# A change to a kernel

A Trainium2 kernel in Tile for eight cores. Each change is traced through the code before it is run; then its result is given, and at the end why.

## The reference

~~~python
import numpy as np
import jax
import jax.numpy as jnp
def _softmax(x, axis=-1):
    return jax.nn.softmax(x, axis=axis)
def _gelu(x):
    return jax.nn.gelu(x, approximate=True)
def _silu(x):
    return jax.nn.silu(x)
def _sigmoid(x):
    return jax.nn.sigmoid(x)
def _layernorm(x, axis=-1, eps=1e-05):
    m = jnp.mean(x, axis=axis, keepdims=True)
    v = jnp.var(x, axis=axis, keepdims=True)
    return (x - m) / jnp.sqrt(v + eps)
def _scatter_add(tgt, idx, src, axis=0):
    return tgt.at[idx].add(src)
def _segment_sum(src, seg, n):
    return jax.ops.segment_sum(src, seg, n)
kernel_name = 'mk_seq_postln_d1_jaxref_r4_e8eba2'
def setup_float32(seed: int=0):
    np.random.seed(seed)
    _w = jnp.asarray
    def _L0_attn_setup():
        import jax, jax.numpy as jnp
        import numpy as np
        B, N, D, BS = (2, 1024, 512, 64)
        def rms_norm(x):
            eps = jnp.asarray(jnp.finfo(x.dtype).eps, x.dtype)
            return x * jax.lax.rsqrt(jnp.mean(x * x, axis=-1, keepdims=True) + eps)
        def la_kernel(q, k, v, bs):
            b, n, d = q.shape
            T = n // bs
            qc = q.reshape(b, T, bs, d).transpose(1, 0, 2, 3)
            kc = k.reshape(b, T, bs, d).transpose(1, 0, 2, 3)
            vc = v.reshape(b, T, bs, d).transpose(1, 0, 2, 3)
            mask = jnp.tril(jnp.ones((bs, bs), q.dtype))
            def step(kv, qkv):
                qt, kt, vt = qkv
                s = jnp.einsum('bid,bjd->bij', qt, kt) * mask
                ot = jnp.einsum('bij,bjd->bid', s, vt) + jnp.einsum('bid,bde->bie', qt, kv)
                kv = kv + jnp.einsum('bjd,bje->bde', kt, vt)
                return (kv, ot)
            kv0 = jnp.zeros((b, d, d), q.dtype)
            _, o = jax.lax.scan(step, kv0, (qc, kc, vc))
            return o.transpose(1, 0, 2, 3).reshape(b, n, d)
        key = jax.random.key(0)
        ks = jax.random.split(key, 6)
        scale = 0.02
        x = jax.random.normal(ks[0], (B, N, D), jnp.float32)
        Wq = jax.random.normal(ks[1], (D, D), jnp.float32) * scale
        Wk = jax.random.normal(ks[2], (D, D), jnp.float32) * scale
        Wv = jax.random.normal(ks[3], (D, D), jnp.float32) * scale
        Wg = jax.random.normal(ks[4], (D, D), jnp.float32) * scale
        Wp = jax.random.normal(ks[5], (D, D), jnp.float32) * scale
        return {'x': x, 'Wq': Wq, 'Wk': Wk, 'Wv': Wv, 'Wg': Wg, 'Wp': Wp}
    _L0_attn_in = _L0_attn_setup()
    def _L0_ffn_setup():
        import jax, jax.numpy as jnp
        import numpy as np
        D_MODEL = 512
        D_EXPERT = 2048
        EPS = 1e-08
        def ternary_quant(w):
            scale = jnp.mean(jnp.abs(w)) + EPS
            q = jnp.clip(jnp.round(w / scale), -1.0, 1.0) * scale
            return w + jax.lax.stop_gradient(q - w)
        key = jax.random.key(0)
        k_x, k_up, k_gate, k_down = jax.random.split(key, 4)
        std_in = 1.0 / np.sqrt(D_MODEL)
        std_exp = 1.0 / np.sqrt(D_EXPERT)
        return {'x': jax.random.normal(k_x, (4, 512, D_MODEL), dtype=jnp.float32), 'W_up': jax.random.normal(k_up, (D_EXPERT, D_MODEL), dtype=jnp.float32) * std_in, 'W_gate': jax.random.normal(k_gate, (D_EXPERT, D_MODEL), dtype=jnp.float32) * std_in, 'W_down': jax.random.normal(k_down, (D_MODEL, D_EXPERT), dtype=jnp.float32) * std_exp}
    _L0_ffn_in = _L0_ffn_setup()
    _d = {'L0_attn_x': _L0_attn_in['x'], 'L0_attn_Wq': _L0_attn_in['Wq'], 'L0_attn_Wk': _L0_attn_in['Wk'], 'L0_attn_Wv': _L0_attn_in['Wv'], 'L0_attn_Wg': _L0_attn_in['Wg'], 'L0_attn_Wp': _L0_attn_in['Wp'], 'L0_ffn_W_up': _L0_ffn_in['W_up'], 'L0_ffn_W_gate': _L0_ffn_in['W_gate'], 'L0_ffn_W_down': _L0_ffn_in['W_down']}
    _x0 = _d['L0_attn_x']
    _d['L0_attn_x'] = jax.random.normal(jax.random.fold_in(jax.random.key(0), 1), (1, 4096, 512), dtype=_x0.dtype)
    del _x0
    return _d
def reference_float32(L0_attn_x, L0_attn_Wq, L0_attn_Wk, L0_attn_Wv, L0_attn_Wg, L0_attn_Wp, L0_ffn_W_up, L0_ffn_W_gate, L0_ffn_W_down):
    def _L0_attn_ref(x, Wq, Wk, Wv, Wg, Wp):
        import jax, jax.numpy as jnp
        import numpy as np
        B, N, D, BS = (2, 1024, 512, 64)
        def rms_norm(x):
            eps = jnp.asarray(jnp.finfo(x.dtype).eps, x.dtype)
            return x * jax.lax.rsqrt(jnp.mean(x * x, axis=-1, keepdims=True) + eps)
        def la_kernel(q, k, v, bs):
            b, n, d = q.shape
            T = n // bs
            qc = q.reshape(b, T, bs, d).transpose(1, 0, 2, 3)
            kc = k.reshape(b, T, bs, d).transpose(1, 0, 2, 3)
            vc = v.reshape(b, T, bs, d).transpose(1, 0, 2, 3)
            mask = jnp.tril(jnp.ones((bs, bs), q.dtype))
            def step(kv, qkv):
                qt, kt, vt = qkv
                s = jnp.einsum('bid,bjd->bij', qt, kt) * mask
                ot = jnp.einsum('bij,bjd->bid', s, vt) + jnp.einsum('bid,bde->bie', qt, kv)
                kv = kv + jnp.einsum('bjd,bje->bde', kt, vt)
                return (kv, ot)
            kv0 = jnp.zeros((b, d, d), q.dtype)
            _, o = jax.lax.scan(step, kv0, (qc, kc, vc))
            return o.transpose(1, 0, 2, 3).reshape(b, n, d)
        xn = rms_norm(x)
        q = jax.nn.silu(jnp.einsum('bnd,od->bno', xn, Wq))
        k = jax.nn.silu(jnp.einsum('bnd,od->bno', xn, Wk))
        v = jax.nn.silu(jnp.einsum('bnd,od->bno', xn, Wv))
        g = jax.nn.sigmoid(jnp.einsum('bnd,od->bno', xn, Wg))
        o = la_kernel(q, k, v, BS) * g
        return jnp.einsum('bnd,od->bno', o, Wp)
    def _L0_ffn_ref(x, W_up, W_gate, W_down):
        import jax, jax.numpy as jnp
        import numpy as np
        D_MODEL = 512
        D_EXPERT = 2048
        EPS = 1e-08
        def ternary_quant(w):
            scale = jnp.mean(jnp.abs(w)) + EPS
            q = jnp.clip(jnp.round(w / scale), -1.0, 1.0) * scale
            return w + jax.lax.stop_gradient(q - w)
        wu = ternary_quant(W_up)
        wg = ternary_quant(W_gate)
        wd = ternary_quant(W_down)
        up = jnp.einsum('bsd,ed->bse', x, wu)
        gate = jnp.einsum('bsd,ed->bse', x, wg)
        hidden = jax.nn.silu(up) * gate
        return jnp.einsum('bse,de->bsd', hidden, wd)
    x = L0_attn_x
    x = _layernorm(x + _L0_attn_ref(x, L0_attn_Wq, L0_attn_Wk, L0_attn_Wv, L0_attn_Wg, L0_attn_Wp), axis=-1)
    x = _layernorm(x + _L0_ffn_ref(x, L0_ffn_W_up, L0_ffn_W_gate, L0_ffn_W_down), axis=-1)
    return x
_drawn_inputs = setup_float32
def setup_float32(seed=0):
    import zlib
    import numpy as np
    out = dict(_drawn_inputs(seed))
    spreads = {}
    factors = {}
    for name, (base, spread) in spreads.items():
        noise = np.random.default_rng([zlib.crc32(name.encode()), seed]).standard_normal(out[name].shape)
        drawn = base * np.exp(spread * noise) if base else spread * noise
        out[name] = jnp.asarray(drawn.astype(out[name].dtype))
    for name, factor in factors.items():
        out[name] = (out[name] * factor).astype(out[name].dtype)
    return out
def setup_inputs():
    return {k: jnp.asarray(v).astype(jnp.bfloat16) for k, v in setup_float32(0).items()}
def reference(**inputs):
    out = reference_float32(**{k: v.astype(jnp.float32) for k, v in inputs.items()})
    return jax.tree.map(lambda v: v.astype(jnp.bfloat16), out)
~~~

## The kernel

This version passes the check below.

~~~python
from contextlib import ExitStack
import concourse.bass as bass
import concourse.tile as tile
from concourse import mybir
from concourse.bass_isa import ReduceOp as RED
from concourse.libnrt import PhysicalAddress, get_dma_mask_from_physical, logical_to_physical_core_id
AF = mybir.ActivationFunctionType
ALU = mybir.AluOpType
AX = mybir.AxisListType
ET = mybir.EngineType
F32 = mybir.dt.float32
BF16 = mybir.dt.bfloat16
I32 = mybir.dt.int32
MESH = ("core_a", "core_b", "hbm")
GROUPS = [list(range(8))]
RMS_EPS = 1.1920928955078125e-07
LN_EPS = 1e-5
Q_EPS = 1e-8
MAGIC = float(0x5F3759DF)
def input_shard_spec():
    return {
        "L0_attn_x": (None, MESH, None),
        "L0_attn_Wg": (("core_a", "core_b"), "hbm"),
        "L0_attn_Wp": (("core_a", "core_b"), "hbm"),
        "L0_ffn_W_up": (MESH, None),
        "L0_ffn_W_gate": (MESH, None),
        "L0_ffn_W_down": (None, MESH),
    }
def kernel(tc, ins, outs):
    nc = tc.nc
    x_d = ins["L0_attn_x"]
    out_d = outs[0]
    P = 128
    H = 256
    with (
        tc.sbuf_pool(name="sb", bufs=1) as sb,
        tc.sbuf_pool(name="wk", bufs=2) as wk,
        tc.psum_pool(name="ptp", bufs=2) as ptp,
        tc.psum_pool(name="pmm", bufs=6) as pmm,
        tc.manual_schedule(engines={ET.PE, ET.Activation, ET.DVE, ET.SP, ET.Pool}),
        ExitStack() as stack,
    ):
        def S(shape, dt, name, tag=None):
            return sb.tile(shape, dt, name=name, tag=tag or name)
        def mm_tile():
            return pmm.tile([P, 512], F32, name="mm")
        def tp_tile():
            return ptp.tile([P, 1024], BF16, name="tp")
        xT = S([P, 4, 512], BF16, "xT")
        wT = {n: S([P, 4, 512], BF16, f"w{n}T") for n in "kvq"}
        gp_nat = S([P, 2, 256], BF16, "gp_nat")
        g_loc = S([P, 264], BF16, "g_loc")
        p_loc = S([P, 256], BF16, "p_loc")
        ugT = S([P, 2, 4, 256], BF16, "ugT")
        dT = S([P, 2, 512], BF16, "dT")
        x_sb = S([P, 4, 512], BF16, "x_sb")
        xv = x_d[0].rearrange("(t p) d -> p t d", p=P)
        nc.sync.dma_start(out=x_sb[:, 0:2, :], in_=xv[:, 0:2, :])
        for c in (0, H):
            nc.sync.dma_start_transpose(out=wT["k"][:, :, c : c + H], in_=ins["L0_attn_Wk"][c : c + H, :])
        nc.sync.dma_start_transpose(out=xT[:, :, H:512], in_=x_d[0][H:512, :])
        nc.sync.dma_start_transpose(out=wT["v"][:, :, 0:H], in_=ins["L0_attn_Wv"][0:H, :])
        nc.sync.dma_start(out=x_sb[:, 2:4, :], in_=xv[:, 2:4, :])
        nc.sync.dma_start_transpose(out=wT["v"][:, :, H:512], in_=ins["L0_attn_Wv"][H:512, :])
        nc.sync.dma_start_transpose(out=wT["q"][:], in_=ins["L0_attn_Wq"][:, :])
        nc.sync.dma_start_transpose(out=ugT[:, 0], in_=ins["L0_ffn_W_up"][:, :])
        nc.sync.dma_start_transpose(out=ugT[:, 1], in_=ins["L0_ffn_W_gate"][:, :])
        nc.sync.dma_start_transpose(out=dT[:], in_=ins["L0_ffn_W_down"][:, :])
        warm = S([P, 512], BF16, "warm")
        nc.vector.memset(warm[:], 0.0)
        tiny = S([P, 1], F32, "tiny")
        nc.vector.memset(tiny[:], 1.0)
        tiny2 = S([P, 1], F32, "tiny2")
        nc.vector.memset(tiny2[:], 1.0)
        eps = S([P, 1], F32, "eps")
        nc.vector.memset(eps[:], LN_EPS)
        eps4 = S([P, 1], F32, "eps4")
        nc.vector.memset(eps4[:], 4.0 * LN_EPS)
        nc.scalar.activation(out=tiny[:], in_=tiny[:], func=AF.Silu)
        ident = S([P, P], BF16, "ident")
        nc.gpsimd.memset(ident[:], 1.0)
        nc.gpsimd.affine_select(out=ident[:], in_=ident[:], compare_op=ALU.is_equal, fill=0.0, base=0, pattern=[[1, P]], channel_multiplier=-1)
        ones = S([P, P], BF16, "ones")
        nc.vector.memset(ones[:], 1.0)
        cmask = S([P, 3 * P], BF16, "cmask")
        g_all = S([P, 8, 264], BF16, "g_all")
        p_all = S([P, 8, 2, P], BF16, "p_all")
        ug_loc = [S([P, 1024], BF16, f"ug_loc{i}") for i in range(2)]
        ug_all = [S([P, 8, 1024], BF16, f"ug_all{i}") for i in range(2)]
        dn_loc = S([P, 1024], BF16, "dn_loc")
        dn_all = S([P, 8, 1024], BF16, "dn_all")
        kv_loc = S([P, 2048], BF16, "kv_loc")
        kv_rcv = S([P, 2048], BF16, "kv_rcv")
        pf_loc = S([P, 2048], BF16, "pf_loc")
        pf_rcv = S([P, 2048], BF16, "pf_rcv")
        o_loc = [S([P, 512], BF16, f"o_loc{t}") for t in range(4)]
        o_rcv = [S([P, 7, 512], BF16, f"o_rcv{t}") for t in range(4)]
        nc.gpsimd.memset(cmask[:], 1.0)
        for b in (0, 2):
            nc.gpsimd.affine_select(out=cmask[:, b * P : (b + 1) * P], in_=cmask[:, b * P : (b + 1) * P], compare_op=ALU.is_ge, fill=0.0, base=0, pattern=[[1, P]], channel_multiplier=-1)
        nc.gpsimd.memset(pf_loc[:, 0:H], 0.0)
        def ln_mv(parts, mv=None):
            if mv is None:
                mv = wk.tile([P, 2], F32, name="mv")[:]
            st = wk.tile([P, len(parts), 6], F32, name="st", tag=f"st{len(parts)}")
            for j, z in enumerate(parts):
                nc.vector.bn_stats(out=st[:, j, :], in_=z)
            nc.vector.bn_aggr(out=mv, in_=st[:].rearrange("p a b -> p (a b)"))
            return mv
        def ln_rstd(mv, e):
            y = wk.tile([P, 1], F32, name="y")
            nc.scalar.activation(out=y[:], in_=mv[:, 1:2], func=AF.Abs_reciprocal_sqrt, bias=e[:])
            return y[:]
        def ln_nmr(mv, y):
            nb = wk.tile([P, 1], F32, name="nb")
            nc.vector.scalar_tensor_tensor(out=nb[:], in0=mv[:, 0:1], scalar=-1.0, in1=y, op0=ALU.mult, op1=ALU.mult)
            return nb
        def ln_dve(out, z, mv, y):
            nc.vector.tensor_scalar(out=out, in0=z, scalar1=mv[:, 0:1], scalar2=y, op0=ALU.subtract, op1=ALU.mult)
        def ln_act(out, z, nb, y):
            nc.scalar.activation(out=out, in_=z, func=AF.Identity, scale=y, bias=nb[:])
        def rsqrt2(y, var, e, t):
            w = wk.tile([P, 2], F32, name="rs_t")
            nc.vector.tensor_scalar(out=t, in0=var, scalar1=e, scalar2=None, op0=ALU.add)
            nc.vector.tensor_scalar(out=y.bitcast(I32), in0=t.bitcast(I32), scalar1=-0.5, scalar2=MAGIC, op0=ALU.mult, op1=ALU.add)
            for _ in range(2):
                nc.vector.tensor_tensor(out=w[:], in0=y, in1=y, op=ALU.mult)
                nc.vector.scalar_tensor_tensor(out=w[:], in0=w[:], scalar=-0.5, in1=t, op0=ALU.mult, op1=ALU.mult)
                nc.vector.scalar_tensor_tensor(out=y, in0=w[:], scalar=1.5, in1=y, op0=ALU.add, op1=ALU.mult)
        def tr4(dst_tile, srcs):
            for i, s in enumerate(srcs):
                nc.tensor.transpose(dst_tile[:, i * P : (i + 1) * P], s, ident[:])
        def evac(eng, out, in_):
            if eng == "a":
                nc.scalar.copy(out=out, in_=in_)
            else:
                nc.vector.tensor_copy(out=out, in_=in_)
        wps = mm_tile()
        def warm_up(n):
            for _ in range(n):
                nc.tensor.matmul(wps[:], lhsT=warm[:, 0:P], rhs=warm[:], start=True, stop=True)
        warm_up(5)
        ss = S([P, 4], F32, "ss")
        msq = S([P, 4], F32, "msq")
        rx = S([P, 4], F32, "rx")
        k_sb = S([P, 4, 512], BF16, "k_sb")
        v_sb = S([P, 4, 512], BF16, "v_sb")
        def x_sq(t):
            junk = wk.tile([P, 512], BF16, name="junk")
            nc.scalar.activation(out=junk[:], in_=x_sb[:, t, :], func=AF.Square, scale=512.0**-0.5, accum_out=ss[:, t : t + 1])
        def x_bn(t):
            st = wk.tile([P, 6], F32, name="st_x")
            mv = wk.tile([P, 2], F32, name="mv_x")
            nc.vector.bn_stats(out=st[:], in_=x_sb[:, t, :])
            nc.vector.bn_aggr(out=mv[:], in_=st[:])
            nc.vector.scalar_tensor_tensor(out=ss[:, t : t + 1], in0=mv[:, 0:1], scalar=mv[:, 0:1], in1=mv[:, 1:2], op0=ALU.mult, op1=ALU.add)
        def x_r(h):
            c = slice(2 * h, 2 * h + 2)
            rsqrt2(rx[:, c], ss[:, c], RMS_EPS, msq[:, c])
        dg = S([P, 512], BF16, "dg")
        rb = S([P, 512], BF16, "rb")
        xnT = S([P, 4, 512], BF16, "xnT")
        def x_rb(h):
            c = slice(h * H, (h + 1) * H)
            for t in (2 * h, 2 * h + 1):
                nc.vector.tensor_scalar(out=dg[:, t * P : (t + 1) * P], in0=ident[:], scalar1=rx[:, t : t + 1], scalar2=None, op0=ALU.mult)
            nc.gpsimd.partition_all_reduce(rb[:, c], dg[:, c], P, RED.add)
        def x_mul(h):
            c = slice(h * H, (h + 1) * H)
            for kd in range(4):
                nc.vector.tensor_tensor(out=xnT[:, kd, c], in0=xT[:, kd, c], in1=rb[:, c], op=ALU.mult)
        def silu(dst, t, ps):
            nc.scalar.activation(out=dst[:, t, :], in_=ps[:], func=AF.Silu, scale=rx[:, t : t + 1])
        def x_tr(t, n):
            for k in range(0, 4, n):
                tp = mm_tile()[:].bitcast(BF16) if t else tp_tile()
                for i in range(n):
                    nc.tensor.transpose(tp[:, i * P : (i + 1) * P], x_sb[:, t, (k + i) * P : (k + i + 1) * P], ident[:])
                nc.vector.tensor_copy(out=xT[:, k : k + n, t * P : (t + 1) * P], in_=tp[:, 0 : n * P].rearrange("p (k n) -> p k n", k=n))
        x_sq(0)
        x_sq(1)
        x_tr(0, 2)
        x_tr(1, 4)
        kp = [mm_tile() for _ in range(4)]
        def proj(nm, ps, t, lo, hi):
            for kd in range(4):
                nc.tensor.matmul(ps[:, lo:hi], lhsT=xT[:, kd, t * P : (t + 1) * P], rhs=wT[nm][:, kd, lo:hi], start=kd == 0, stop=kd == 3)
        for c in (0, H):
            for t in (0, 1):
                proj("k", kp[t], t, c, c + H)
        x_r(0)
        x_rb(0)
        for t in (2, 3):
            proj("k", kp[t], t, 0, 512)
        for t in (0, 1):
            silu(k_sb, t, kp[t])
        for i, n in enumerate("gp"):
            nc.scalar.dma_start(out=gp_nat[:, i, :], in_=ins[f"L0_attn_W{n}"][:, :])
        x_sq(2)
        x_bn(3)
        x_mul(0)
        x_r(1)
        x_rb(1)
        x_mul(1)
        vp = [mm_tile() for _ in range(4)]
        for t, c in ((0, 0), (1, 0), (2, 0), (0, H), (1, H), (3, 0), (2, H), (3, H)):
            proj("v", vp[t], t, c, c + H)
        for t in (0, 1):
            silu(v_sb, t, vp[t])
        for t in (2, 3):
            silu(k_sb, t, kp[t])
        for t in (2, 3):
            silu(v_sb, t, vp[t])
        kT = S([P, 4, 4, P], BF16, "kT", tag="wkT")
        nc.sync.dma_start_transpose(out=kT[:].rearrange("p t k n -> p (t k) n"), in_=k_sb[:].rearrange("p t d -> p (t d)"))
        gtp = tp_tile()
        tr4(gtp, [gp_nat[:, i, k * P : (k + 1) * P] for i in range(2) for k in range(2)])
        kva = S([P, 2048], BF16, "kva")
        def kv_half(h):
            for kd in range(4):
                ps = mm_tile()
                for t in (2 * h, 2 * h + 1):
                    nc.tensor.matmul(ps[:], lhsT=k_sb[:, t, kd * P : (kd + 1) * P], rhs=v_sb[:, t, :], start=t == 2 * h, stop=t == 2 * h + 1)
                sl = slice(kd * 512, (kd + 1) * 512)
                if h == 0:
                    nc.scalar.copy(out=kva[:, sl], in_=ps[:])
                else:
                    nc.vector.tensor_tensor(out=kv_loc[:, sl], in0=ps[:], in1=kva[:, sl], op=ALU.add)
        asum = S([P, 3], F32, "asum")
        junk_w = S([P, 2, 1024], BF16, "junk_w", tag="pf2")
        def abs_sum(i, w, on_act):
            out = asum[:, i : i + 1]
            w = w.rearrange("p a b -> p (a b)")
            if on_act:
                nc.scalar.activation(out=junk_w[:, i - 1], in_=w, func=AF.Abs, accum_out=out)
            else:
                nc.vector.tensor_reduce(out=out, in_=w, axis=AX.X, op=ALU.add, apply_absolute_value=True)
        nc.vector.memset(g_loc[:, 262:264], 0.0)
        nc.vector.tensor_copy(out=g_loc[:, 0:256], in_=gtp[:, 0:256])
        nc.vector.tensor_copy(out=p_loc[:], in_=gtp[:, 256:512])
        cc = stack.enter_context(tc.collective(
            replica_groups=GROUPS,
            shared_outs=[g_all[:], p_all[:], ug_all[0][:], ug_all[1][:], dn_all[:], kv_rcv[:], pf_rcv[:], *[o[:] for o in o_rcv]],
            sems=10,
        ))
        sem = list(cc.sems)
        def bcast(dst, src, s, **kw):
            inc = cc.remote_dma_broadcast_einops(dst, src, remote_sem=sem[s], **kw)
            cc.wait_inc(sem[s], inc, acquire=[dst])
        kv_half(0)
        kv_half(1)
        abs_sum(0, ugT[:, 0], False)
        abs_sum(1, ugT[:, 1], True)
        abs_sum(2, dT[:], True)
        bcast(kv_rcv[:], kv_loc[:], 1, rearrange="R p (S f) -> S p (R f)", sizes={"S": 8})
        nc.vector.tensor_copy(out=g_loc[:, 256:259], in_=asum[:])
        nc.vector.tensor_tensor(out=g_loc[:, 259:262], in0=asum[:], in1=g_loc[:, 256:259], op=ALU.subtract)
        bcast(g_all[:], g_loc[:], 0, repeat="R p f -> S p R f")
        p_inc = cc.remote_dma_broadcast_einops(p_all[:].rearrange("p r k o -> p r (k o)"), p_loc[:], remote_sem=sem[2], repeat="R p f -> S p R f")
        nc.gpsimd.tensor_scalar(out=tiny2[:], in0=tiny2[:], scalar1=1.0, scalar2=None, op0=ALU.mult)
        def tern(eng, dst, src, i):
            pos = wk.tile([P, 4, P], BF16, name="pos", tag=f"pos{eng is nc.gpsimd}")
            neg = wk.tile([P, 4, P], BF16, name="neg", tag=f"neg{eng is nc.gpsimd}")
            eng.tensor_scalar(out=pos[:], in0=src, scalar1=thr[:, i : i + 1], scalar2=None, op0=ALU.is_gt)
            eng.tensor_scalar(out=neg[:], in0=src, scalar1=nthr[:, i : i + 1], scalar2=None, op0=ALU.is_lt)
            eng.tensor_tensor(out=dst, in0=pos[:], in1=neg[:], op=ALU.subtract)
        qT = S([P, 4, 512], BF16, "qT")
        tg = S([P, 4, 512], BF16, "tg")
        def proj_t(i, ot):
            ps = mm_tile()
            for kd in range(4):
                w = wT["q"][:, kd, ot * P : (ot + 1) * P] if i == 0 else g_all[:, 2 * ot + kd // 2, (kd % 2) * P : (kd % 2 + 1) * P]
                nc.tensor.matmul(ps[:], lhsT=w, rhs=xnT[:, kd, :], start=kd == 0, stop=kd == 3)
            if i == 0:
                nc.scalar.activation(out=qT[:, ot, :], in_=ps[:], func=AF.Silu)
            else:
                nc.scalar.activation(out=tg[:, ot, :], in_=ps[:], func=AF.Tanh, scale=0.5)
        for ot in range(4):
            proj_t(0, ot)
        sps = [mm_tile(), mm_tile()]
        for kds in ((0, 1, 2), (3,)):
            for h in range(2):
                b = h * H
                for kd in kds:
                    nc.tensor.matmul(sps[h][:, 0:H], lhsT=kT[:, 2 * h, kd, :], rhs=qT[:, kd, b : b + H], start=kd == 0, stop=False)
                    nc.tensor.matmul(sps[h][:, H : H + P], lhsT=kT[:, 2 * h + 1, kd, :], rhs=qT[:, kd, b + P : b + H], start=False, stop=kd == 3)
        sh1 = S([P, 8, H], BF16, "sh1", tag="og0")
        sh2 = S([P, 8, H], BF16, "sh2", tag="wvT")
        kr = kv_rcv[:].rearrange("p (r f) -> p r f", r=8)
        pl = pf_loc[:].rearrange("p (r f) -> p r f", r=8)
        nc.vector.tensor_copy(out=sh1[:, 0], in_=kr[:, 0])
        nc.vector.tensor_tensor(out=sh1[:, 1:7], in0=kr[:, 1:7], in1=kr[:, 0:6], op=ALU.add)
        nc.vector.tensor_copy(out=pl[:, 1:3], in_=sh1[:, 0:2])
        nc.vector.tensor_tensor(out=sh2[:, 2:7], in0=sh1[:, 2:7], in1=sh1[:, 0:5], op=ALU.add)
        nc.vector.tensor_copy(out=pl[:, 3:5], in_=sh2[:, 2:4])
        nc.vector.tensor_tensor(out=pl[:, 5:6], in0=sh2[:, 4:5], in1=kr[:, 0:1], op=ALU.add)
        nc.vector.tensor_tensor(out=pl[:, 6:7], in0=sh2[:, 5:6], in1=sh1[:, 1:2], op=ALU.add)
        nc.vector.tensor_tensor(out=pl[:, 7:8], in0=sh2[:, 6:7], in1=sh2[:, 2:3], op=ALU.add)
        pf_inc = cc.remote_dma_broadcast_einops(pf_rcv[:], pf_loc[:], remote_sem=sem[2], rearrange="R p (S f) -> S p (R f)", sizes={"S": 8})
        cc.wait_inc(sem[2], p_inc + pf_inc, acquire=[pf_rcv[:], p_all[:]])
        sT = []
        for h in range(2):
            s = S([P, 3 * P], BF16, f"sT{h}")
            nc.vector.tensor_tensor(out=s[:], in0=sps[h][:, 0 : 3 * P], in1=cmask[:], op=ALU.mult)
            sT.append(s)
        for ot in range(3):
            proj_t(1, ot)
        sbp = mm_tile()
        nc.tensor.matmul(sbp[:, 0:48], lhsT=ones[:], rhs=g_all[:, :, 256:262], start=True, stop=True)
        ssw = S([P, 3], F32, "ssw")
        nc.vector.tensor_reduce(out=ssw[:], in_=sbp[:, 0:48].rearrange("p (r h c) -> p c r h", r=8, c=3), axis=AX.XY, op=ALU.add)
        scl = S([P, 3], F32, "scl")
        thr = S([P, 3], F32, "thr")
        nthr = S([P, 3], F32, "nthr")
        sgd = S([P, 1], F32, "sgd")
        nc.vector.tensor_scalar(out=scl[:], in0=ssw[:], scalar1=1.0 / 1048576.0, scalar2=Q_EPS, op0=ALU.mult, op1=ALU.add)
        nc.vector.tensor_scalar(out=thr[:], in0=scl[:], scalar1=0.5, scalar2=None, op0=ALU.mult)
        nc.vector.tensor_scalar(out=nthr[:], in0=scl[:], scalar1=-0.5, scalar2=None, op0=ALU.mult)
        nc.vector.tensor_tensor(out=sgd[:], in0=scl[:, 1:2], in1=scl[:, 2:3], op=ALU.mult)
        def ug_tern(eng, et):
            for i in range(2):
                tern(eng, ug_loc[et][:, i * 512 : (i + 1) * 512].rearrange("p (k e) -> p k e", k=4), ugT[:, i, :, et * P : (et + 1) * P], i)
            bcast(ug_all[et][:], ug_loc[et][:], 3 + et, repeat="R p f -> S p R f")
        ug_tern(nc.vector, 0)
        ug_tern(nc.gpsimd, 1)
        proj_t(1, 3)
        nc.scalar.activation(out=tiny[:], in_=tiny[:], func=AF.Abs_reciprocal_sqrt)
        og = S([P, 4, 512], BF16, "og", tag="kv_loc")
        pf2 = S([P, 2048], BF16, "pf2")
        po = {}
        def pv(h, *prs, e2s=(0, 1)):
            for pr in prs:
                if e2s[0] == 0:
                    po[h, pr] = mm_tile()
                ps = po[h, pr]
                for e2 in e2s:
                    et = 2 * pr + e2
                    c = e2 * H
                    nc.tensor.matmul(ps[:, c : c + H], lhsT=v_sb[:, 2 * h, et * P : (et + 1) * P], rhs=sT[h][:, 0:H], start=e2 == 0, stop=False)
                    nc.tensor.matmul(ps[:, c + P : c + H], lhsT=v_sb[:, 2 * h + 1, et * P : (et + 1) * P], rhs=sT[h][:, H : H + P], start=False, stop=False)
        def inter(h, pr):
            st = (pf_rcv, pf2)[h]
            ps = po[h, pr]
            for e2 in range(2):
                et = 2 * pr + e2
                c = e2 * H
                for kd in range(4):
                    nc.tensor.matmul(ps[:, c : c + H], lhsT=st[:, kd * 512 + et * P : kd * 512 + (et + 1) * P], rhs=qT[:, kd, h * H : (h + 1) * H], start=False, stop=e2 == 1 and kd == 3)
        def gate(h, pr):
            nc.vector.scalar_tensor_tensor(
                out=og[:, 2 * pr : 2 * pr + 2, h * H : (h + 1) * H],
                in0=tg[:, 2 * pr : 2 * pr + 2, h * H : (h + 1) * H],
                scalar=1.0,
                in1=po[h, pr][:].rearrange("p (e n) -> p e n", e=2),
                op0=ALU.add,
                op1=ALU.mult,
            )
        x1 = S([P, 4, 512], BF16, "x1")
        x1T = S([P, 4, 512], BF16, "x1T")
        zp = [None] * 4
        def out_proj(t, *ets):
            if 0 in ets:
                zp[t] = mm_tile()
            for et in ets:
                nc.tensor.matmul(zp[t][:], lhsT=og[:, et, t * P : (t + 1) * P], rhs=p_all[:, et // 2 :: 2, et % 2, :], start=et == 0, stop=et == 3)
        def resid(t, z=None):
            if z is None:
                z = wk.tile([P, 512], F32, name="z")[:]
            nc.vector.scalar_tensor_tensor(out=z, in0=x_sb[:, t, :], scalar=2.0, in1=zp[t][:], op0=ALU.mult, op1=ALU.add)
            return z
        def x1_tr(t, eng):
            tp = tp_tile()
            tr4(tp, [x1[:, t, kd * P : (kd + 1) * P] for kd in range(4)])
            evac(eng, x1T[:, :, t * P : (t + 1) * P], tp[:, 0:512].rearrange("p (k n) -> p k n", k=4))
        pv(0, 0, 1)
        for pr in range(2):
            inter(0, pr)
            gate(0, pr)
            c = slice(0, 512) if pr == 0 else slice(512, 2048)
            nc.vector.tensor_tensor(out=pf2[:, c], in0=pf_rcv[:, c], in1=kva[:, c], op=ALU.add)
        pv(1, 0)
        pv(1, 1, e2s=(0,))
        out_proj(0, 0, 1, 2, 3)
        out_proj(1, 0, 1, 2, 3)
        z0 = resid(0)
        mv0 = ln_mv([z0])
        y0 = ln_rstd(mv0, eps4)
        z1 = resid(1)
        nb0 = ln_nmr(mv0, y0)
        ln_act(x1[:, 0, :], z0, nb0, y0)
        pv(1, 1, e2s=(1,))
        inter(1, 0)
        gate(1, 0)
        mv1 = ln_mv([z1])
        y1 = ln_rstd(mv1, eps4)
        inter(1, 1)
        gate(1, 1)
        nb1 = ln_nmr(mv1, y1)
        ln_act(x1[:, 1, :], z1, nb1, y1)
        x1_tr(0, "d")
        out_proj(2, 0, 1)
        out_proj(3, 0, 1)
        out_proj(2, 2, 3)
        out_proj(3, 2, 3)
        x1_tr(1, "a")
        z23 = S([P, 2, 512], F32, "z23", tag="k_sb")
        mv23 = wk.tile([P, 2, 2], F32, name="mv23")
        y23 = wk.tile([P, 2], F32, name="y23")
        for i in range(2):
            resid(2 + i, z23[:, i])
        for i in range(2):
            ln_mv([z23[:, i]], mv23[:, i])
        nc.scalar.activation(out=y23[:], in_=mv23[:, :, 1], func=AF.Abs_reciprocal_sqrt, bias=eps4[:])
        nc.scalar.activation(out=tiny[:], in_=tiny[:], func=AF.Silu)
        for i in range(2):
            ln_dve(x1[:, 2 + i, :], z23[:, i], mv23[:, i], y23[:, i : i + 1])
        hT = [S([P, 4, 512], BF16, f"hT{i}", tag=n) for i, n in enumerate(("wkT", "wvT", "xT", "xnT"))]
        def ug_tiles(n):
            pu = mm_tile()
            if n <= H:
                return pu[:, 0:n], pu[:, n : 2 * n]
            return pu[:, 0:n], mm_tile()[:, 0:n]
        def ug_mm(pp, j, lo, hi, off=0):
            R, et = j % 8, j // 8
            for i, ps in enumerate(pp):
                for kd in range(4):
                    w = (i * 4 + kd) * P
                    nc.tensor.matmul(ps[:, off : off + hi - lo], lhsT=ug_all[et][:, R, w : w + P], rhs=x1T[:, kd, lo:hi], start=kd == 0, stop=kd == 3)
        def ug_act(pp, j, lo, hi):
            n = hi - lo
            gu, pg = pp
            su = wk.tile([P, 512], BF16, name="su")
            nc.scalar.activation(out=su[:, 0:n], in_=gu, func=AF.Silu, scale=scl[:, 0:1])
            nc.vector.scalar_tensor_tensor(out=hT[j // 4][:, j % 4, lo:hi], in0=pg, scalar=sgd[:], in1=su[:, 0:n], op0=ALU.mult, op1=ALU.mult)
        def up_gate(j, lo, hi):
            pp = ug_tiles(hi - lo)
            ug_mm(pp, j, lo, hi)
            ug_act(pp, j, lo, hi)
        NA = 8
        def a_blk(i, k, g):
            return hT[2 * (1 - k) + g][:, :, i * P : (i + 1) * P]
        def b_blk(k, n):
            c = (1 - k) * 512 + n * H
            return dn_all[:, :, c : c + H]
        A_SUM = [(7, (0, 1), (1, 1), ALU.subtract), (5, (0, 0), (0, 1), ALU.add), (1, (0, 0), (1, 1), ALU.add), (2, (1, 0), (1, 1), ALU.add), (6, (1, 0), (0, 0), ALU.subtract)]
        B_SUM = [(3, (0, 1), (1, 1), ALU.subtract), (4, (1, 0), (0, 0), ALU.subtract), (1, (0, 0), (1, 1), ALU.add), (7, (1, 0), (1, 1), ALU.add), (6, (0, 0), (0, 1), ALU.add)]
        sap = [S([P, 2, 8, P], BF16, f"sa{i}", tag=n) for i, n in enumerate(("k_sb", "x_sb", "pf_loc"))]
        sa = {r[0]: sap[i // 2][:, i % 2] for i, r in enumerate(A_SUM)}
        sbm = {r[0]: S([P, 8, H], BF16, f"sb{r[0]}", tag=n) for r, n in zip(B_SUM, ("qT", "tg", "v_sb", "kva", "pf2"))}
        def a_sum(i):
            m, p, q, op = A_SUM[i]
            for g in range(2):
                nc.vector.tensor_tensor(out=sa[m][:, 4 * g : 4 * g + 4], in0=a_blk(*p, g), in1=a_blk(*q, g), op=op)
        def b_sum(i):
            m, p, q, op = B_SUM[i]
            nc.vector.tensor_tensor(out=sbm[m][:], in0=b_blk(*p), in1=b_blk(*q), op=op)
        def st_a(m, k):
            if m in (3, 4):
                return a_blk(0 if m == 3 else 1, 0 if m == 3 else 1, k // 4)[:, k % 4, :]
            return sa[m][:, k]
        def st_b(m, k):
            if m in (2, 5):
                return b_blk(0 if m == 2 else 1, 0 if m == 2 else 1)[:, k, :]
            return sbm[m][:, k, :]
        pp = [ug_tiles(H), ug_tiles(H)]
        for c in (0, P):
            for j in (0, 1):
                ug_mm(pp[j], j, c, c + P, c)
        for j in (0, 1):
            ug_act(pp[j], j, 0, H)
        for j in range(2, NA - 1):
            up_gate(j, 0, H)
        x1_tr(2, "d")
        x1_tr(3, "a")
        up_gate(NA - 1, 0, H)
        for et in range(2):
            tern(nc.vector, dn_loc[:, et * 512 : (et + 1) * 512].rearrange("p (k e) -> p k e", k=4), dT[:, et].rearrange("p (k e) -> p k e", k=4), 2)
        bcast(dn_all[:], dn_loc[:], 5, repeat="R p f -> S p R f")
        for j in range(NA, 16):
            up_gate(j, 0, 512)
            if 10 <= j < 15:
                b_sum(j - 10)
        for j in range(NA):
            up_gate(j, H, 512)
            if j < 5:
                a_sum(j)
        def down(ps, t, lo, hi, first):
            for n, j in enumerate(range(16)):
                R, et = j % 8, j // 8
                nc.tensor.matmul(ps, lhsT=hT[j // 4][:, j % 4, t * P : (t + 1) * P], rhs=dn_all[:, R, et * 512 + lo : et * 512 + hi], start=first and n == 0, stop=n == 15)
        nc.scalar.activation(out=tiny[:], in_=tiny[:], func=AF.Abs_reciprocal_sqrt)
        def strassen(m):
            ps = mm_tile()
            for k in range(8):
                nc.tensor.matmul(ps[:, 0:H], lhsT=st_a(m, k), rhs=st_b(m, k), start=k == 0, stop=k == 7)
            return ps[:, 0:H]
        ov = out_d[0].rearrange("(r t p) d -> t p r d", r=8, p=P)
        def send(t):
            s = sem[6 + t]
            for arm in tc.SwitchCoreId([ET.Pool, ET.SP], n=512):
                rank = arm.logical % 8
                phys = [logical_to_physical_core_id(arm.logical - rank + r, node_id_4=arm.node_id_4, trn_type="TRN2") for r in range(8)]
                masks = [get_dma_mask_from_physical(phys[r], phys[0]) for r in range(8)]
                if rank == 0:
                    nc.sync.dma_start(out=ov[t][:, 0, :], in_=o_loc[t][:])
                    cc.wait_inc(s, sum(m.bit_count() for m in masks[1:]), acquire=[o_rcv[t][:]])
                    nc.sync.dma_start(out=ov[t][:, 1:8, :], in_=o_rcv[t][:])
                else:
                    to = PhysicalAddress.from_phys(phys[0], node_id=arm.node_id_4)
                    cc.remote_dma(o_rcv[t][:, rank - 1, :], o_loc[t][:], remote_sem=s, pid=to.pnc, routing_id=to.rid, dma_engine_mask=masks[rank])
        za = wk.tile([P, 512], F32, name="z")
        zb = wk.tile([P, 512], F32, name="z")
        za1, za2, zb1, zb2 = za[:, 0:H], za[:, H:512], zb[:, 0:H], zb[:, H:512]
        def acc(out, a, b, op=ALU.add):
            nc.vector.tensor_tensor(out=out, in0=a, in1=b, op=op)
        def finish(t, z):
            mv = ln_mv([z])
            y = ln_rstd(mv, eps)
            ln_dve(o_loc[t][:], z, mv, y)
            send(t)
        m = strassen(3)
        acc(za2, x1[:, 0, H:512], m)
        acc(zb2, x1[:, 1, H:512], m)
        m = strassen(4)
        acc(za1, x1[:, 0, 0:H], m)
        acc(zb1, x1[:, 1, 0:H], m)
        m = strassen(5)
        acc(za1, za1, m, ALU.subtract)
        acc(za2, za2, m)
        m = strassen(1)
        acc(za1, za1, m)
        acc(zb2, zb2, m)
        m = strassen(7)
        acc(za1, za1, m)
        finish(0, za[:])
        m = strassen(2)
        acc(zb1, zb1, m)
        acc(zb2, zb2, m, ALU.subtract)
        m = strassen(6)
        acc(zb2, zb2, m)
        finish(1, zb[:])
        ps = mm_tile()
        down(ps[:], 2, 0, 512, True)
        z = wk.tile([P, 512], F32, name="z")
        acc(z[:], ps[:], x1[:, 2, :])
        finish(2, z[:])
        C = 384
        zc = wk.tile([P, C], F32, name="zc")
        ps = mm_tile()
        down(ps[:, 0:C], 3, 0, C, True)
        acc(zc[:], ps[:, 0:C], x1[:, 3, 0:C])
        ps = mm_tile()
        nc.tensor.matmul(ps[:, 0 : 512 - C], lhsT=ident[:], rhs=x1[:, 3, C:512], start=True, stop=False)
        down(ps[:, 0 : 512 - C], 3, C, 512, False)
        mv = ln_mv([zc[:], ps[:, 0 : 512 - C]])
        zd = wk.tile([P, 512 - C], F32, name="zd")
        nc.vector.tensor_scalar(out=zd[:], in0=ps[:, 0 : 512 - C], scalar1=mv[:, 0:1], scalar2=None, op0=ALU.subtract)
        y = ln_rstd(mv, eps)
        nc.scalar.activation(out=o_loc[3][:, C:512], in_=zd[:], func=AF.Copy, scale=y)
        ln_dve(o_loc[3][:, 0:C], zc[:], mv, y)
        send(3)
~~~

## The check

Each version is built for the chip and then run in the instruction-level simulator with its race detector on. The run must end, and the outputs must be finite and agree with the reference within bounds. A version can fail by a data race, a semaphore race, a deadlock, NaN or inf, wrong values, a read of memory that it has not written, or a refusal by the build. The simulator fills memory that was never written with NaN and refuses most reads of bytes that still belong to an earlier tile. Tile gives a tile its slot at its first write; tiles of one tag take their slots in the order in which the code first writes them, while other ready work may be reordered; a deadlock over slots is found when the kernel is built.

## Change 1, to the kernel above

~~~diff
--- before.py
+++ after.py
@@ -323,6 +323,9 @@
             bcast(ug_all[et][:], ug_loc[et][:], 3 + et, repeat="R p f -> S p R f")
         ug_tern(nc.vector, 0)
         ug_tern(nc.gpsimd, 1)
+        for et in range(2):
+            tern(nc.gpsimd, dn_loc[:, et * 512 : (et + 1) * 512].rearrange("p (k e) -> p k e", k=4), dT[:, et].rearrange("p (k e) -> p k e", k=4), 2)
+        bcast(dn_all[:], dn_loc[:], 5, repeat="R p f -> S p R f")
         proj_t(1, 3)
         nc.scalar.activation(out=tiny[:], in_=tiny[:], func=AF.Abs_reciprocal_sqrt)
         og = S([P, 4, 512], BF16, "og", tag="kv_loc")
@@ -437,31 +440,100 @@
             ug_mm(pp, j, lo, hi)
             ug_act(pp, j, lo, hi)
         NA = 8
+        def acc(out, a, b, op=ALU.add):
+            nc.vector.tensor_tensor(out=out, in0=a, in1=b, op=op)
+        PAIRS = ((9, 10), (12, 13))
+        wsum = [S([P, 4, 2, 2, P], BF16, f"ws{i}", tag=n) for i, n in enumerate(("x_sb", "wqT"))]
+        xsum = S([P, 4, 2, H], BF16, "xsum", tag="qT")
+        def w_blk(pi, r, k):
+            j = PAIRS[pi][r]
+            return ug_all[j // 8][:, j % 8, :].rearrange("p (i k e) -> p i k e", i=2, k=4)[:, :, 2 * k : 2 * k + 2, :]
+        def x_blk(k, h):
+            return x1T[:, 2 * k : 2 * k + 2, h * H : (h + 1) * H]
+        def w_sums(eng, pi):
+            s = [wsum[pi][:, n] for n in range(4)]
+            eng.tensor_tensor(out=s[0], in0=w_blk(pi, 1, 0), in1=w_blk(pi, 1, 1), op=ALU.add)
+            eng.tensor_tensor(out=s[1], in0=s[0], in1=w_blk(pi, 0, 0), op=ALU.subtract)
+            eng.tensor_tensor(out=s[2], in0=w_blk(pi, 0, 0), in1=w_blk(pi, 1, 0), op=ALU.subtract)
+            eng.tensor_tensor(out=s[3], in0=w_blk(pi, 0, 1), in1=s[1], op=ALU.subtract)
+        def x_sums():
+            t = [xsum[:, n] for n in range(4)]
+            acc(t[0], x_blk(0, 1), x_blk(0, 0), ALU.subtract)
+            acc(t[1], x_blk(1, 1), t[0], ALU.subtract)
+            acc(t[2], x_blk(1, 1), x_blk(0, 1), ALU.subtract)
+            acc(t[3], t[1], x_blk(1, 0), ALU.subtract)
+        def pair(pi, j):
+            def prod(m):
+                ps = mm_tile()
+                a = {1: w_blk(pi, 0, 0), 2: w_blk(pi, 0, 1), 3: wsum[pi][:, 3], 4: w_blk(pi, 1, 1), 5: wsum[pi][:, 0], 6: wsum[pi][:, 1], 7: wsum[pi][:, 2]}[m]
+                b = {1: x_blk(0, 0), 2: x_blk(1, 0), 3: x_blk(1, 1), 4: xsum[:, 3], 5: xsum[:, 0], 6: xsum[:, 1], 7: xsum[:, 2]}[m]
+                for i in range(2):
+                    for k in range(2):
+                        nc.tensor.matmul(ps[:, i * H : (i + 1) * H], lhsT=a[:, i, k, :], rhs=b[:, k, :], start=k == 0, stop=k == 1)
+                return ps[:]
+            def out_a(c):
+                su = wk.tile([P, 512], BF16, name="su")
+                nc.scalar.activation(out=su[:, 0:H], in_=c[:, 0:H], func=AF.Silu, scale=scl[:, 0:1])
+                return su
+            def out_v(r, h, c, su):
+                j = PAIRS[pi][r]
+                nc.vector.scalar_tensor_tensor(out=hT[j // 4][:, j % 4, h * H : (h + 1) * H], in0=c[:, H:512], scalar=sgd[:], in1=su[:, 0:H], op0=ALU.mult, op1=ALU.mult)
+            uu = S([P, 2, 512], F32, f"uu{pi}", tag=("kv_loc", "pf_loc")[pi])
+            cx = S([P, 2, 512], F32, f"cx{pi}", tag=("og0", "k_sb")[pi])
+            u2, u3, c11, c22 = uu[:, 0], uu[:, 1], cx[:, 0], cx[:, 1]
+            s1 = wk.tile([P, 512], F32, name="z")[:]
+            p1 = prod(1)
+            nc.scalar.copy(out=s1, in_=p1)
+            p2 = prod(2)
+            acc(c11, s1, p2)
+            s00 = out_a(c11)
+            p6 = prod(6)
+            acc(u2, s1, p6)
+            p5 = prod(5)
+            out_v(0, 0, c11, s00)
+            c12 = s1
+            acc(c12, u2, p5)
+            pp = ug_tiles(512)
+            ug_mm(pp, j, 0, 512)
+            p7 = prod(7)
+            p4 = prod(4)
+            p3 = prod(3)
+            ug_act(pp, j, 0, 512)
+            acc(u3, u2, p7)
+            acc(c22, u3, p5)
+            s11 = out_a(c22)
+            acc(u3, u3, p4)
+            s10 = out_a(u3)
+            out_v(1, 1, c22, s11)
+            acc(c12, c12, p3)
+            s01 = out_a(c12)
+            out_v(1, 0, u3, s10)
+            out_v(0, 1, c12, s01)
         def a_blk(i, k, g):
             return hT[2 * (1 - k) + g][:, :, i * P : (i + 1) * P]
         def b_blk(k, n):
             c = (1 - k) * 512 + n * H
             return dn_all[:, :, c : c + H]
-        A_SUM = [(7, (0, 1), (1, 1), ALU.subtract), (5, (0, 0), (0, 1), ALU.add), (1, (0, 0), (1, 1), ALU.add), (2, (1, 0), (1, 1), ALU.add), (6, (1, 0), (0, 0), ALU.subtract)]
-        B_SUM = [(3, (0, 1), (1, 1), ALU.subtract), (4, (1, 0), (0, 0), ALU.subtract), (1, (0, 0), (1, 1), ALU.add), (7, (1, 0), (1, 1), ALU.add), (6, (0, 0), (0, 1), ALU.add)]
-        sap = [S([P, 2, 8, P], BF16, f"sa{i}", tag=n) for i, n in enumerate(("k_sb", "x_sb", "pf_loc"))]
-        sa = {r[0]: sap[i // 2][:, i % 2] for i, r in enumerate(A_SUM)}
-        sbm = {r[0]: S([P, 8, H], BF16, f"sb{r[0]}", tag=n) for r, n in zip(B_SUM, ("qT", "tg", "v_sb", "kva", "pf2"))}
-        def a_sum(i):
-            m, p, q, op = A_SUM[i]
+        def a_sum(n):
+            s = [sap[n // 2][:, n % 2] for n in range(4)]
             for g in range(2):
-                nc.vector.tensor_tensor(out=sa[m][:, 4 * g : 4 * g + 4], in0=a_blk(*p, g), in1=a_blk(*q, g), op=op)
-        def b_sum(i):
-            m, p, q, op = B_SUM[i]
-            nc.vector.tensor_tensor(out=sbm[m][:], in0=b_blk(*p), in1=b_blk(*q), op=op)
+                c = slice(4 * g, 4 * g + 4)
+                p, q, op = ((a_blk(1, 0, g), a_blk(1, 1, g), ALU.add), (s[0][:, c], a_blk(0, 0, g), ALU.subtract), (a_blk(0, 0, g), a_blk(1, 0, g), ALU.subtract), (a_blk(0, 1, g), s[1][:, c], ALU.subtract))[n]
+                acc(s[n][:, c], p, q, op)
+        sbm = []
+        def b_sum(eng, n):
+            sbm.append(S([P, 8, H], BF16, f"sb{n}", tag=("tg", "v_sb", "kva", "pf2")[n])[:])
+            p, q = ((b_blk(0, 1), b_blk(0, 0)), (b_blk(1, 1), sbm[0]), (b_blk(1, 1), b_blk(0, 1)), (sbm[min(n, 1)], b_blk(1, 0)))[n]
+            eng.tensor_tensor(out=sbm[n], in0=p, in1=q, op=ALU.subtract)
         def st_a(m, k):
-            if m in (3, 4):
-                return a_blk(0 if m == 3 else 1, 0 if m == 3 else 1, k // 4)[:, k % 4, :]
-            return sa[m][:, k]
+            if m in (1, 2, 4):
+                return a_blk(m // 4, int(m > 1), k // 4)[:, k % 4, :]
+            n = {5: 0, 6: 1, 7: 2, 3: 3}[m]
+            return sap[n // 2][:, n % 2, k]
         def st_b(m, k):
-            if m in (2, 5):
-                return b_blk(0 if m == 2 else 1, 0 if m == 2 else 1)[:, k, :]
-            return sbm[m][:, k, :]
+            if m in (1, 2, 3):
+                return b_blk(int(m > 1), m // 3)[:, k, :]
+            return sbm[{5: 0, 6: 1, 7: 2, 4: 3}[m]][:, k]
         pp = [ug_tiles(H), ug_tiles(H)]
         for c in (0, P):
             for j in (0, 1):
@@ -473,16 +545,19 @@
         x1_tr(2, "d")
         x1_tr(3, "a")
         up_gate(NA - 1, 0, H)
-        for et in range(2):
-            tern(nc.vector, dn_loc[:, et * 512 : (et + 1) * 512].rearrange("p (k e) -> p k e", k=4), dT[:, et].rearrange("p (k e) -> p k e", k=4), 2)
-        bcast(dn_all[:], dn_loc[:], 5, repeat="R p f -> S p R f")
-        for j in range(NA, 16):
-            up_gate(j, 0, 512)
-            if 10 <= j < 15:
-                b_sum(j - 10)
+        for pi in range(2):
+            w_sums(nc.gpsimd, pi)
+        x_sums()
+        up_gate(8, 0, 512)
+        pair(0, 11)
+        pair(1, 14)
+        up_gate(15, 0, 512)
+        for i in range(4):
+            b_sum(nc.gpsimd, i)
+        sap = [S([P, 2, 8, P], BF16, f"sa{i}", tag=n) for i, n in enumerate(("x_sb", "wqT"))]
         for j in range(NA):
             up_gate(j, H, 512)
-            if j < 5:
+            if j < 4:
                 a_sum(j)
         def down(ps, t, lo, hi, first):
             for n, j in enumerate(range(16)):
@@ -511,33 +586,33 @@
         za = wk.tile([P, 512], F32, name="z")
         zb = wk.tile([P, 512], F32, name="z")
         za1, za2, zb1, zb2 = za[:, 0:H], za[:, H:512], zb[:, 0:H], zb[:, H:512]
-        def acc(out, a, b, op=ALU.add):
-            nc.vector.tensor_tensor(out=out, in0=a, in1=b, op=op)
         def finish(t, z):
             mv = ln_mv([z])
             y = ln_rstd(mv, eps)
             ln_dve(o_loc[t][:], z, mv, y)
             send(t)
+        uw = S([P, 2, H], F32, "uw", tag="og0")
+        s1, u2 = uw[:, 0], uw[:, 1]
+        m = strassen(1)
+        nc.scalar.copy(out=s1, in_=m)
+        acc(za1, x1[:, 0, 0:H], m)
+        m = strassen(2)
+        acc(za1, za1, m)
+        m = strassen(6)
+        acc(u2, s1, m)
+        m = strassen(5)
+        acc(za2, u2, m)
+        acc(zb2, x1[:, 1, H:512], m)
+        acc(za2, za2, x1[:, 0, H:512])
         m = strassen(3)
-        acc(za2, x1[:, 0, H:512], m)
-        acc(zb2, x1[:, 1, H:512], m)
+        acc(za2, za2, m)
+        finish(0, za[:])
+        m = strassen(7)
+        acc(u2, u2, m)
+        acc(zb2, zb2, u2)
+        acc(zb1, x1[:, 1, 0:H], u2)
         m = strassen(4)
-        acc(za1, x1[:, 0, 0:H], m)
-        acc(zb1, x1[:, 1, 0:H], m)
-        m = strassen(5)
-        acc(za1, za1, m, ALU.subtract)
-        acc(za2, za2, m)
-        m = strassen(1)
-        acc(za1, za1, m)
-        acc(zb2, zb2, m)
-        m = strassen(7)
-        acc(za1, za1, m)
-        finish(0, za[:])
-        m = strassen(2)
         acc(zb1, zb1, m)
-        acc(zb2, zb2, m, ALU.subtract)
-        m = strassen(6)
-        acc(zb2, zb2, m)
         finish(1, zb[:])
         ps = mm_tile()
         down(ps[:], 2, 0, 512, True)
~~~

### Trace

1. The diff in order.
 - Hunk 1: the `dn_loc` ternary moves from DVE to `nc.gpsimd`, ahead of `proj_t(1, 3)`; its broadcast into `dn_all` on `sem[5]` moves with it.
 - Hunk 2a: `acc` is defined earlier. New tiles: `wsum` (tags `x_sb`, `wqT`), `xsum` (tag `qT`), `uu` (tags `kv_loc`, `pf_loc`), `cx` (tags `og0`, `k_sb`), plus `s1` in the `wk` tag `z`. `pair` computes expert blocks (9,10) and (12,13) by seven products, with j=11 and j=14 computed inside.
 - Hunk 2b: `a_sum`, `b_sum`, `st_a`, `st_b` change to another seven-product scheme; `sbm` uses tags `tg`, `v_sb`, `kva`, `pf2`.
 - Hunk 3: the loop over j = 8..15 becomes 8, `pair(0, 11)`, `pair(1, 14)`, 15. `w_sums` and `b_sum` run on Pool, and `sap` uses tags `x_sb` and `wqT`.
 - Hunk 4: the final combination uses new signs and `uw` (tag `og0`).

2. Moved ternary: are its inputs written? `thr` and `nthr` are written by DVE above `ug_tern`, and `dT` comes from the early transposing load. The Pool calls use the `posTrue`/`negTrue` tags with two buffers, after `ug_tern(nc.gpsimd, 1)`. All operands are in SBUF, so the rule that GpSimd cannot touch PSUM is respected. `dn_all` has no earlier tenant, and `sem[5]` still serves one broadcast. The `acquire=[dst]` wait travels with the call. This closes.

3. Slot sizes. `wsum` has 4·2·2·128 = 2048 bf16 elements, 4096 bytes, as `x_sb` and `wqT` have. `xsum` has 4·2·256 = 2048 bf16 elements, equal to `qT`. `uu` and `cx` have 2·512 fp32 elements, 4096 bytes, equal to `kv_loc`, `pf_loc`, `sh1` and `k_sb`. `uw` has 2048 bytes. No tag grows.

4. Slot lifetimes. Is any old tenant read after the new first write?
 - `x_sb` is last read by `resid(3)`, before `ws0`. `ws0` is last read by `pair(0)`, before `sa0` is written in `a_sum(0)`.
 - `wqT` is last read by `proj_t(0, 3)`; then come `ws1` and `sa1`.
 - `qT` is last read by `inter(1, 1)`, and `og` (tag `kv_loc`) by `out_proj(3, 2, 3)`.
 - `k_sb` goes to `z23`, then to `cx1`, after the `ln_dve` reads of `z23`.
 - `og0` goes from `sh1` to `cx0` to `uw`.
 Each release precedes the next tenant in program order, so Tile's waits are satisfiable.

5. PSUM slots in `pair`, six buffers. p1, p2, p6, p5 and the two tiles of `pp` are the first six. p7 needs p1 gone (`nc.scalar.copy(out=s1, in_=p1)`), p4 needs p2 gone (`acc(c11, s1, p2)`), and p3 needs p6 gone (`acc(u2, s1, p6)`). None of those readers waits for p7, p4 or p3. Pair 1's p1 may need p5's slot, freed by `acc(c22, u3, p5)`, which depends only on pair 0. No cycle appears.

6. `su` slots, two buffers: s00, the `ug_act` tile, s11, s10, s01. s01 needs s11 released by `out_v(1, 1, c22, s11)`, which DVE issues before `acc(c12, c12, p3)`. Both precede the ACT work for s01, so it proceeds.

7. Tag `z`: z0, z1, the two `s1` tiles, `za`, `zb`, then `z` for t=2. `za1` is first written before `zb2`, matching allocation order. This closes.

8. PSUM groups in `prod`: i=0 starts at k=0 and ends at k=1, then i=1 starts in the same bank. The Trainium skill's PSUM page says a start clears the written-bits of the bank, not the data. The finished first half survives, since nothing accumulates into it again. Each DVE `acc` has at most one PSUM input. This closes.

9. `w_blk` views 1024 columns as (2, 4, 128) and takes two of the four k blocks, giving [128, 2, 2, 128]. `a[:, i, k, :]` is [128, 128] and `b[:, k, :]` is [128, 256]. Shapes fit.

10. Do the seven products recombine? Let A be the weight blocks and B the `x_blk` blocks, each indexed (row, column). `w_sums` gives S1 = A21+A22, S2 = S1−A11, S3 = A11−A21, S4 = A12−S2. `x_sums` gives T1 = B12−B11, T2 = B22−T1, T3 = B22−B12, and `acc(t[3], t[1], x_blk(1, 0), ALU.subtract)` gives T4 = T2−B21. Products: P1 = A11·B11, P2 = A12·B21, P3 = S4·B22, P4 = A22·T4, P5 = S1·T1, P6 = S2·T2, P7 = S3·T3.

11. Numbers for the check: A = [[1,2],[3,4]], B = [[5,6],[9,8]]. The true result is C11 = 23, C12 = 22, C21 = 51, C22 = 50. S = 7, 6, −2, −4 and T = 1, 7, 2, −2. P1..P7 = 5, 18, −32, −8, 7, 42, −4.
 - C11: P1+P2 = 23, right.
 - u2 = P1+P6 = 47. C12 = 47+7−32 = 22, right.
 - u3 = 47−4 = 43. C22 = 43+7 = 50, right.
 - C21: `acc(u3, u3, p4)` uses the default `ALU.add`, giving 43−8 = 35 instead of 51. The identity needs U3 − P4.

12. Could an operand be negated elsewhere so that the addition is right? For m=4, `prod` takes `w_blk(pi, 1, 1)` and `xsum[:, 3]`, both with the signs above; `acc` passes `in0=a, in1=b`, so T4 is T2−B21. Nothing flips it. u3 then feeds `out_a(u3)` and `out_v(1, 0, u3, s10)`, so the hidden rows of j=10 and j=13 for tokens 0..255 are off by 2·P4 before the SiLU.

13. The down projection repeats this. `b_sum` n=3 computes `sbm[1] - b_blk(1, 0)`, again T2−B21, and `st_a(4, k)` is `a_blk(1, 1, ...)`. The end does `acc(zb1, x1[:, 1, 0:H], u2)` with u2 now U3, then `acc(zb1, zb1, m)` with m = P4 added. Half the columns of row tile 1 carry an error of 2·P4, a full contraction over half of the hidden width, before the layer norm. The other three blocks follow the correct combinations, apart from the damaged hidden rows.

14. Race check of the final reads: `nc.scalar.copy(out=s1, in_=m)` and `acc(za1, ..., m)` read one bank from ACT and DVE. Tile serializes two engines on the same bank, so no conflict arises.

15. Weighing: steps 2 to 9 and 14 find no stall, race, unwritten read or illegal operand. The sign in steps 11 to 13 is certain on every schedule, finite, and as large as the values themselves in the affected quarter of row tiles 0 and 1. The forecast is finite but wrong outputs.

Verdict before the run: it gives wrong values (chance of passing: 4 in 100).

### Result

The version gave wrong values.

~~~text
AssertionError: relative error 1.844938e-01 > 2e-2
assert 0.18449376416524643 < 0.02
~~~

## Trying a fix

Steps 11 to 13 found the fault. The relative error 1.844938e-01 above 2e-2 is likely the twice-P4 error, made at `acc(u3, u3, p4)` and again at `acc(zb1, zb1, m)`. Both need subtraction, since each fourth sum is T2 minus B21 at both sites.

~~~diff
--- before.py
+++ after.py
@@ -503,5 +503,5 @@
             acc(c22, u3, p5)
             s11 = out_a(c22)
-            acc(u3, u3, p4)
+            acc(u3, u3, p4, ALU.subtract)
             s10 = out_a(u3)
             out_v(1, 1, c22, s11)
@@ -613,5 +613,5 @@
         acc(zb1, x1[:, 1, 0:H], u2)
         m = strassen(4)
-        acc(zb1, zb1, m)
+        acc(zb1, zb1, m, ALU.subtract)
         finish(1, zb[:])
         ps = mm_tile()
~~~

In step 11's numbers, 43 minus -8 gives 51, the true lower left block, and the down projection uses the same identity. Operands, writes and dependencies stay as they were, so no slot or wait changes. The other three blocks match their formulas. What remains is a second fault hidden by the large error, or bf16 rounding of the sums `xsum` and `sap` above 2e-2; both look unlikely. Chance of passing: 93 in 100.

The patched version passed the check.

The run confirms that the two subtractions bring the outputs within bounds; the patched version was not run on a chip. It cures the fault and gives up nothing of the change: same operands, same products, same order. The run does not split the error between `pair` and the down projection, since no run tested either hunk alone. The printed code shows no further place to mend.

## Why change 1 failed

The deciding rule is algebra read from the code: with T4 = T2 − B21, the lower left block is U3 − P4, where U3 = P1 + P6 + P7. Before the change, j=10 and j=13 were accumulated directly over all four k blocks. The old down projection paired `(4, (1, 0), (0, 0), ALU.subtract)` with an added fourth product, which was right there. A chip would be harmed too, since it would execute the same additions.

The trace in hindsight. Steps 11 to 13 decided it, and they hold: they run the small example through the code's own operand order and look for a compensating sign at both places. Step 5 says "p1, p2, p6, p5 and the two tiles of `pp` are the first six" and p3 needs p6 gone; that holds counting from the pair's own p1, and the readers named do free those slots. Step 14 closes its doubt correctly. The patched version, which differs only in two signs, settles the doubts on slots, PSUM turnover, Pool operands and the moved broadcast for the simulator.

To carry over. When a matrix product is rewritten as a Strassen-type seven-product scheme, run every output block through a small numeric example using the code's own operand order and default operator, at each place the scheme is used.
